# A change to a kernel

A Trainium2 kernel in Tile for eight cores. Each change is traced through the code before it is run; then its result is given, and at the end why.

## The inputs

From the reference program:

~~~python
kernel_name = 'mk_prb_d2_jaxref_r8_179cee'
~~~

The reference program's inputs, by name, type and shape, before any split over the cores:

~~~text
L0_attn_x: bfloat16 [4, 1024, 128]
L0_attn_w_kv_down: bfloat16 [128, 128]
L0_attn_w_kv_up: bfloat16 [128, 2048]
L0_attn_w_q: bfloat16 [128, 1024]
L0_attn_w_out: bfloat16 [1024, 128]
L0_ffn_w_gate: bfloat16 [352, 128]
L0_ffn_w_up: bfloat16 [352, 128]
L0_ffn_w_down: bfloat16 [128, 352]
L1_attn_wq: bfloat16 [128, 128]
L1_attn_bq: bfloat16 [128]
L1_attn_wk: bfloat16 [128, 128]
L1_attn_bk: bfloat16 [128]
L1_attn_wv: bfloat16 [128, 128]
L1_attn_bv: bfloat16 [128]
L1_attn_wo: bfloat16 [128, 128]
L1_attn_bo: bfloat16 [128]
L1_attn_rel_bias: bfloat16 [32, 16]
L1_ffn_W1: bfloat16 [512, 128]
L1_ffn_b1: bfloat16 [512]
L1_ffn_W2: bfloat16 [128, 512]
L1_ffn_b2: bfloat16 [128]
~~~

## The kernel

This version passes the check below.

~~~python
import numpy as np
from concourse import bass, mybir
from concourse.libnrt import (
    PhysicalAddress,
    get_dma_mask_from_physical,
    logical_to_physical_core_id,
    TRN2_NUM_CORES_PER_NODE as NODE,
)
AF = mybir.ActivationFunctionType
ALU = mybir.AluOpType
AX = mybir.AxisListType
F32, F16, BF, U32, I32 = (mybir.dt.float32, mybir.dt.float16, mybir.dt.bfloat16, mybir.dt.uint32, mybir.dt.int32)
GROUPS = [list(range(8))]
NEG = -1.0e30
S8 = float(np.sqrt(8.0))
EXPMASK = 0x7F800000
SHIFT = 25.0
RC_HI, RC_LO = 1e27, 1e-35
def input_shard_spec():
    b = ("core_a", "core_b")
    return {
        "L0_attn_x": (b, None, None),
        "L0_attn_w_q": (None, "hbm"),
        "L0_attn_w_out": ("hbm", None),
        "L0_ffn_w_gate": ("hbm", None),
        "L0_ffn_w_up": ("hbm", None),
        "L0_ffn_w_down": (None, "hbm"),
    }
def _phys(arm, rank):
    base = arm.logical - arm.logical % 8
    return logical_to_physical_core_id((base + rank) % NODE, arm.node_id_4, trn_type="TRN2")
def _route(arm, dst_rank):
    pd = _phys(arm, dst_rank)
    return dict(
        dma_engine_mask=get_dma_mask_from_physical(arm.pa.phys % NODE, pd),
        pid=PhysicalAddress.from_phys(pd).pnc,
        routing_id=arm.pa.rid,
    )
def _n_engines(arm, src, dst):
    return bin(get_dma_mask_from_physical(_phys(arm, src), _phys(arm, dst))).count("1")
def _buckets():
    r = np.arange(-127, 257)
    n = r
    nf = np.maximum(n, 1).astype(np.float32)
    large = 16 + (np.log(nf / np.float32(16)) / np.float32(np.log(8.0)) * np.float32(16)).astype(np.int32)
    large = np.minimum(large, 31)
    return np.maximum(np.where(n < 16, n, large), 0)
def kernel(tc, ins, outs):
    nc = tc.nc
    out = outs[0]
    mm = nc.tensor.matmul
    V, A, G = nc.vector, nc.scalar, nc.gpsimd
    import ml_dtypes
    eye = np.eye(128)
    kk, qq = np.meshgrid(np.arange(128), np.arange(128), indexing="ij")
    mT = np.where(kk > qq, NEG, 0.0)
    c_f32 = nc.inline_tensor(eye.astype(np.float32), name="c_eye32")
    c_f16 = nc.inline_tensor(eye.astype(np.float16), name="c_eye16")
    c_flip = nc.inline_tensor(eye[::-1].astype(np.float16), name="c_flip")
    c_bf = nc.inline_tensor(np.concatenate([eye, mT, mT.T], 1).astype(ml_dtypes.bfloat16), name="c_bf")
    sel = np.zeros((128, 8, 128))
    for p in range(2):
        for h in range(8):
            sel[64 * p + h, h, :] = 1.0
    c_sel = nc.inline_tensor(sel.astype(np.float16), name="c_sel")
    bk = _buckets()
    oh = (np.arange(32)[:, None] == bk[None, :]).astype(np.float32)
    oh[31, :] -= 1.0
    c_oh = nc.inline_tensor(oh.astype(ml_dtypes.bfloat16), name="c_oh")
    qL = np.zeros((5, 4, 4, 32))
    kL = np.zeros((5, 4, 4, 32))
    kL[0, :, :, 8] = 1.0
    for r in range(4):
        qL[1 + r, :, :, 9 + r] = S8
    qR = np.zeros((2, 5, 512))
    kR = np.zeros((5, 1024))
    qR[:, 0] = 1.0
    kR[0] = 1.0
    for r in range(3):
        qR[:, 1 + r, : 128 * (r + 1)] = 1.0
        kR[1 + r, 128 * (r + 1) : 128 * (r + 2)] = 1.0
    qR[0, 4] = 1.0
    kR[4, 512:] = 1.0
    c_qL = nc.inline_tensor(qL.reshape(5, 512).astype(np.float16), name="c_qL")
    c_kL = nc.inline_tensor(kL.reshape(5, 512).astype(np.float16), name="c_kL")
    c_qR = nc.inline_tensor(qR.reshape(10, 512).astype(np.float16), name="c_qR")
    c_kR = nc.inline_tensor(kR.astype(np.float16), name="c_kR")
    hf = np.zeros((2, 128, 1), np.float32)
    hf[1] = 1.0
    c_hf = nc.inline_tensor(hf.reshape(256, 1), name="c_hf")
    from contextlib import ExitStack
    with ExitStack() as es:
        cp = es.enter_context(tc.sbuf_pool(name="cp", bufs=1))
        wk2 = es.enter_context(tc.sbuf_pool(name="wk2", bufs=2))
        dr = es.enter_context(tc.tile_pool(name="dr", bufs=1, space=bass.MemoryType.DRAM))
        def T(shape, dt, name, tag=None):
            return cp.tile(shape, dt, name=name, tag=tag or name)
        pid_s = nc.sync.partition_id()
        h_s = pid_s % 2
        pid_v = nc.vector.partition_id()
        h_v = pid_v % 2
        xb = T([128, 8, 128], BF, "xb")
        xsrc = ins["L0_attn_x"][:, :, :].rearrange("b (t p) c -> p (b t) c", p=128)
        nc.sync.dma_start(out=xb[:, 0:4, :], in_=xsrc[:, 0:4, :])
        nc.scalar.dma_start(out=xb[:, 4:8, :], in_=xsrc[:, 4:8, :])
        id16 = T([128, 128], F16, "id16")
        nc.scalar.dma_start(out=id16[:], in_=c_f16[:, :])
        wkvd = T([128, 128], BF, "wkvd")
        nc.scalar.dma_start(out=wkvd[:], in_=ins["L0_attn_w_kv_down"][:, :])
        wq0 = T([128, 512], BF, "wq0")
        nc.scalar.dma_start(out=wq0[:], in_=ins["L0_attn_w_q"][:, :])
        wkv = T([128, 2, 512], BF, "wkv")
        wsrc = ins["L0_attn_w_kv_up"]
        nc.sync.dma_start(out=wkv[:, 0, :], in_=wsrc[:, bass.ds(h_s * 512, 512)])
        nc.sync.dma_start(out=wkv[:, 1, :], in_=wsrc[:, bass.ds(h_s * 512 + 1024, 512)])
        cbf = T([128, 3, 128], BF, "cbf")
        nc.sync.dma_start(out=cbf[:], in_=c_bf[:, :].rearrange("p (a b) -> p a b", a=3))
        idbf, mskT, mskN = cbf[:, 0, :], cbf[:, 1, :], cbf[:, 2, :]
        csel = T([128, 8, 128], F16, "csel")
        nc.sync.dma_start(out=csel[:], in_=c_sel[:, :, :])
        id32 = T([128, 128], F32, "id32")
        nc.sync.dma_start(out=id32[:], in_=c_f32[:, :])
        wgu = T([88, 4, 128], BF, "wgu")
        nc.sync.dma_start(out=wgu[:, 0:2, :], in_=ins["L0_ffn_w_gate"][:, :].rearrange("(a p) c -> p a c", p=88))
        nc.sync.dma_start(out=wgu[:, 2:4, :], in_=ins["L0_ffn_w_up"][:, :].rearrange("(a p) c -> p a c", p=88))
        wdn = T([128, 176], BF, "wdn")
        nc.sync.dma_start(out=wdn[:], in_=ins["L0_ffn_w_down"][:, :])
        wo0 = T([128, 4, 128], BF, "wo0")
        nc.sync.dma_start(out=wo0[:], in_=ins["L0_attn_w_out"][:, :].rearrange("(c p) n -> p c n", p=128))
        wl1raw = {}
        for nm in ("wq", "wk", "wv", "wo"):
            wl1raw[nm] = T([128, 128], BF, "l1" + nm)
            nc.sync.dma_start(out=wl1raw[nm][:], in_=ins["L1_attn_" + nm][:, :])
        rb = T([32, 16], BF, "rb")
        nc.sync.dma_start(out=rb[:], in_=ins["L1_attn_rel_bias"][:, :])
        coh = T([32, 384], BF, "coh")
        nc.sync.dma_start(out=coh[:], in_=c_oh[:, :])
        flip = T([128, 128], F16, "flip")
        nc.sync.dma_start(out=flip[:], in_=c_flip[:, :])
        hfl = T([128, 1], F32, "hfl")
        nc.sync.dma_start(out=hfl[:], in_=c_hf[bass.ds(h_s * 128, 128), :])
        qLt = T([5, 4, 4, 32], F16, "qLt")
        kLt = T([5, 4, 4, 32], F16, "kLt")
        qRt = T([5, 512], F16, "qRt")
        kRt = T([5, 1024], F16, "kRt")
        bqk = T([1, 2, 128], BF, "bqk")
        nc.sync.dma_start(out=qLt[:].rearrange("r a b c -> r (a b c)"), in_=c_qL[:, :])
        nc.sync.dma_start(out=kLt[:].rearrange("r a b c -> r (a b c)"), in_=c_kL[:, :])
        nc.sync.dma_start(out=qRt[:], in_=c_qR[bass.ds(h_s * 5, 5), :])
        nc.sync.dma_start(out=kRt[:], in_=c_kR[:, :])
        nc.sync.dma_start(out=bqk[:, 0, :], in_=ins["L1_attn_bq"][:].unsqueeze(0))
        nc.sync.dma_start(out=bqk[:, 1, :], in_=ins["L1_attn_bk"][:].unsqueeze(0))
        wt1 = T([128, 4, 128], BF, "w1w")
        nc.sync.dma_start(out=wt1[:], in_=ins["L1_ffn_W1"][:, :].rearrange("(c p) n -> p c n", p=128))
        wt2 = T([128, 4, 128], BF, "w2w")
        nc.sync.dma_start(out=wt2[:], in_=ins["L1_ffn_W2"][:, :].rearrange("p (c n) -> p c n", c=4))
        b1 = T([128, 4], BF, "b1")
        bvc = T([128, 1], BF, "bvc")
        bob2 = T([1, 2, 128], BF, "bob2")
        with nc.allow_non_contiguous_dma(reason="bias columns"):
            nc.sync.dma_start(out=b1[:], in_=ins["L1_ffn_b1"][:].rearrange("(c p) -> p c", p=128))
            nc.sync.dma_start(out=bvc[:], in_=ins["L1_attn_bv"][:].unsqueeze(1))
        nc.sync.dma_start(out=bob2[:, 0, :], in_=ins["L1_attn_bo"][:].unsqueeze(0))
        nc.sync.dma_start(out=bob2[:, 1, :], in_=ins["L1_ffn_b2"][:].unsqueeze(0))
        rx = T([128, 8, 128], F16, "rx")
        gat = T([128, 8, 4, 128], BF, "gat")
        G.memset(gat[:], 0.0)
        ones32 = T([128, 128], F32, "ones32")
        G.memset(ones32[:], 1.0)
        mneg = [T([128, 128], F16, f"mneg{i}") for i in range(2)]
        for i in range(2):
            G.memset(mneg[i][:], 0.0)
        v0 = T([128, 8, 8, 65], F16, "v0")
        G.memset(v0[:, :, :, 64:65], 1.0)
        def ln_stats(src, n, nm):
            st = T([128, n, 6], F32, nm + "st")
            mv = T([128, n, 2], F32, nm + "mv")
            for t in range(n):
                V.bn_stats(out=st[:, t, :], in_=src(t))
                V.bn_aggr(out=mv[:, t, :], in_=st[:, t, :])
            v = T([128, n], F32, nm + "v")
            V.tensor_scalar(out=v[:], in0=mv[:, :, 1], scalar1=1e-5, scalar2=None, op0=ALU.add)
            yi = T([128, n], I32, nm + "yi")
            V.tensor_scalar(out=yi[:], in0=v[:].bitcast(I32), scalar1=1, scalar2=None, op0=ALU.arith_shift_right)
            V.tensor_scalar(out=yi[:], in0=yi[:], scalar1=-1.0, scalar2=float(0x5F3759DF), op0=ALU.mult, op1=ALU.add)
            cur = yi[:].bitcast(F32)
            a = T([128, n], F32, nm + "a")
            for it in range(3):
                r = T([128, n], F32, f"{nm}r{it}")
                V.scalar_tensor_tensor(out=a[:], in0=cur, scalar=-0.5, in1=cur, op0=ALU.mult, op1=ALU.mult)
                V.tensor_tensor(out=a[:], in0=a[:], in1=v[:], op=ALU.mult)
                V.scalar_tensor_tensor(out=r[:], in0=a[:], scalar=1.5, in1=cur, op0=ALU.add, op1=ALU.mult)
                cur = r[:]
            return mv, r
        def quant(x3, P, nb, out3, nm):
            am = T([P, nb], F32, nm + "am")
            V.tensor_reduce(out=am[:], in_=x3, axis=AX.X, op=ALU.max, apply_absolute_value=True)
            sc = T([P, nb], F32, nm + "sc")
            V.tensor_scalar(out=sc[:], in0=am[:], scalar1=float(np.float32(1.0 / 6.0)), scalar2=1e-12, op0=ALU.mult, op1=ALU.max)
            rc = T([P, nb], F32, nm + "rc")
            V.tensor_scalar(out=rc[:], in0=sc[:], scalar1=1.0 + 2.0**-22, scalar2=None, op0=ALU.mult)
            V.reciprocal(rc[:], rc[:])
            y = wk2.tile([P, nb, 16], F32, tag="qy", name=nm + "y")
            bc = lambda ap: ap.unsqueeze(2).to_broadcast([P, nb, 16])
            G.tensor_tensor(out=y[:], in0=x3, in1=bc(rc[:]), op=ALU.mult)
            K = wk2.tile([P, nb, 16], F32, tag="qK", name=nm + "K")
            V.tensor_scalar(out=K[:].bitcast(U32), in0=y[:].bitcast(U32), scalar1=EXPMASK, scalar2=None, op0=ALU.bitwise_and)
            V.tensor_scalar(out=K[:], in0=K[:], scalar1=1.0, scalar2=1.5 * 2.0**22, op0=ALU.max, op1=ALU.mult)
            V.tensor_tensor(out=y[:], in0=y[:], in1=K[:], op=ALU.add)
            V.tensor_tensor(out=y[:], in0=y[:], in1=K[:], op=ALU.subtract)
            G.tensor_tensor(out=out3, in0=y[:], in1=bc(sc[:]), op=ALU.mult)
        blk = lambda i: slice(128 * i, 128 * i + 128)
        with tc.collective(replica_groups=GROUPS, shared_outs=[rx[:], gat[:]], sems=5) as cc:
            l0 = ExitStack()
            order = lambda: tc.manual_schedule(engines={mybir.EngineType.PE})
            ps0 = l0.enter_context(tc.psum_pool(name="ps0", bufs=2))
            pp0 = l0.enter_context(tc.sbuf_pool(name="pp0", bufs=5))
            def big(name):
                return ps0.tile([128, 1024], F32, tag="st", bufs=3, name=name)
            def small(name, dt=F32):
                return ps0.tile([128, 512 if dt == F32 else 1024], dt, tag="m", bufs=2, name=name)
            xn = T([128, 8, 128], F32, "xn", "x32")
            xn16 = T([128, 8, 128], F16, "xn16", "x16")
            xnT = T([128, 1024], F16, "xnT", "xT")
            latT = T([128, 1024], F16, "latT")
            qT = T([128, 4, 1024], F16, "qT", "qT")
            kT = T([128, 4, 1024], F16, "kT", "kT")
            oT = T([128, 8, 512], F16, "oT")
            tx = T([128, 8, 128], F16, "tx")
            xs = T([128, 8, 128], F32, "xs")
            rcs = T([128, 8, 8], F32, "rcs")
            stats = {}
            def ln0(n):
                stats[n] = mv, r = ln_stats(lambda t: xb[:, 4 * n + t, :], 4, f"ln0{n}")
                for t in range(4):
                    V.tensor_scalar(out=xn16[:, 4 * n + t, :], in0=xb[:, 4 * n + t, :], scalar1=mv[:, t, 0:1], scalar2=r[:, t : t + 1], op0=ALU.subtract, op1=ALU.mult)
                for t in range(4):
                    G.tensor_scalar(out=xn[:, 4 * n + t, :], in0=xb[:, 4 * n + t, :], scalar1=mv[:, t, 0:1], scalar2=r[:, t : t + 1], op0=ALU.subtract, op1=ALU.mult)
            def front_a(n):
                s = slice(512 * n, 512 * n + 512)
                pt = small("pxT", F16)
                for t in range(4):
                    nc.tensor.transpose(pt[:, blk(t)], xn16[:, 4 * n + t, :], id16[:])
                A.copy(out=xnT[:, s], in_=pt[:, 0:512])
                p = small("plat")
                mm(p[:], wkvd[:], xnT[:, s], start=True, stop=True)
                pq = []
                for c in (0, 2):
                    pq.append(big("pq"))
                    for d in range(2):
                        mm(pq[-1][:, 512 * d : 512 * d + 512], wq0[:, blk(c + d)], xnT[:, s], start=True, stop=True)
                V.tensor_copy(latT[:, s], p[:])
                for c in (0, 2):
                    A.mul(qT[:, c : c + 2, s], pq[c // 2][:].rearrange("p (c n) -> p c n", c=2), 0.125)
            def front_k(n):
                s = slice(512 * n, 512 * n + 512)
                for c in (0, 2):
                    p = big("pk")
                    for d in range(2):
                        mm(p[:, 512 * d : 512 * d + 512], wkv[:, 0, blk(c + d)], latT[:, s], start=True, stop=True)
                    (V.tensor_copy if c == 0 or n else A.copy)(out=kT[:, c : c + 2, s], in_=p[:].rearrange("p (c n) -> p c n", c=2))
            def front_v(n):
                for t in (4 * n, 4 * n + 2):
                    p = big("pv")
                    for d in range(2):
                        mm(p[:, 512 * d : 512 * d + 512], latT[:, blk(t + d)], wkv[:, 1, :], start=True, stop=True)
                    (V.tensor_copy if t % 4 else A.copy)(out=v0[:, t : t + 2, :, 0:64], in_=p[:].rearrange("p (t h d) -> p t h d", t=2, h=8))
            def rows(par):
                return slice(64 * par, 64 * par + 64)
            def normalise(j, po, par, hs):
                V.reciprocal(rcs[:, j, 4 * par : 4 * par + 4], po[:, :, 64])
                V.tensor_tensor(out=o16s[j][:].rearrange("p a b d -> p (a b) d")[:, hs, :], in0=po[:, :, 0:64], in1=rcs[:, j, 4 * par : 4 * par + 4].unsqueeze(2).to_broadcast([128, 4, 64]), op=ALU.mult)
            o16s = {}
            def true_tile(j):
                mt = true_max(j)
                true_exp(j, mt)
            def true_banks(j, par):
                hs = [2 * c + par for c in range(4)]
                off = [(h, i) for h in hs for i in range(j)]
                return [[(h, j) for h in hs]] + [off[4 * b : 4 * b + 4] for b in range(len(off) // 4)]
            def true_max(j):
                mp = wk2.tile([128, 8, 8], F32, tag="mp", name="mp")
                for b in range(j + 1):
                    for par in range(2):
                        bl = true_banks(j, par)[b]
                        tl = big("s")
                        if b == 0:
                            mm(tl[:, 0:512], idbf, mskN.unsqueeze(1).to_broadcast([128, 4, 128]), start=True, stop=False)
                        for n, (h, i) in enumerate(bl):
                            mm(tl[:, blk(n)], qT[rows(par), h // 2, blk(j)], kT[rows(par), h // 2, blk(i)], start=(b > 0 and n == 0), stop=(n == 3))
                        t3 = tl[:, 0:512].rearrange("p (n k) -> p n k", n=4)
                        if b == 0:
                            V.tensor_reduce(out=mp[:, par::2, j], in_=t3, axis=AX.X, op=ALU.max)
                        else:
                            for n, (h, i) in enumerate(bl):
                                V.tensor_reduce(out=mp[:, h, i : i + 1], in_=tl[:, blk(n)], axis=AX.X, op=ALU.max)
                mg = mneg[j % 2]
                V.tensor_reduce(out=mg[:, 0:8], in_=mp[:, :, 0 : j + 1], axis=AX.X, op=ALU.max, negate=True)
                V.tensor_copy(mg[:, 64:72], mg[:, 0:8])
                return mg
            def true_exp(j, mg):
                o16s[j] = wk2.tile([128, 2, 4, 64], F16, tag="o16", name="o16")
                p = small("pm", F16)
                nc.tensor.transpose(p[:, 0:128], mg[:], id16[:])
                mt = wk2.tile([128, 128], F16, tag="mt", name="mt")
                V.tensor_copy(mt[:], p[:, 0:128])
                for par in range(2):
                    po = small("po")
                    po3 = po[:, 0:260].rearrange("p (h d) -> p h d", h=4)
                    pus = {}
                    for b in range(j + 1):
                        bl = true_banks(j, par)[b]
                        tl = big("st")
                        if b == 0:
                            mm(tl[:, 0:512], idbf, mskT.unsqueeze(1).to_broadcast([128, 4, 128]), start=True, stop=False)
                        for n, (h, i) in enumerate(bl):
                            mm(tl[:, blk(n)], kT[rows(par), h // 2, blk(i)], qT[rows(par), h // 2, blk(j)], start=(b > 0 and n == 0), stop=False)
                        for n, (h, i) in enumerate(bl):
                            mm(tl[:, blk(n)], csel[rows(par), h, :], mt[rows(par), :], start=False, stop=(n == 3))
                        pu = wk2.tile([128, 512], BF, tag="put", bufs=8, name="put")
                        A.activation(pu[:], tl[:, 0:512], AF.Exp)
                        for n in range(4):
                            pus[bl[n]] = pu[:, blk(n)]
                    for c in range(4):
                        h = 2 * c + par
                        for i in range(j + 1):
                            mm(po3[:, c, :], pus[(h, i)], v0[:, i, h, :], start=(i == 0), stop=(i == j))
                    normalise(j, po3, par, slice(par, 8, 2))
                transpose_o(j)
                return mt
            def transpose_o(j):
                p = small("poT", F16)
                for c in range(4):
                    nc.tensor.transpose(p[:, blk(c)], o16s[j][:, c // 2, 2 * (c % 2) : 2 * (c % 2) + 2, :].rearrange("p a b -> p (a b)") , id16[:])
                V.tensor_copy(oT[:, j, :], p[:, 0:512])
            pend = []
            pos = {}
            def unit(j, c):
                w = 128 * (j + 1)
                tl = [big("st") for _ in range(2)]
                for i in range(j + 1):
                    for par in range(2):
                        mm(tl[par][:, blk(i)], kT[rows(par), c, blk(i)], qT[rows(par), c, blk(j)], start=(i % 4 == 0), stop=(i % 4 == 3 or i == j))
                pu = pp0.tile([128, 2, w], BF, tag="pu", name="pu")
                for par in range(2):
                    h = 2 * c + par
                    A.activation(pu[:, par, :], tl[par][:, 0:w], AF.Exp, bias=nb[:, h : h + 1])
                G.affine_select(out=pu[:, :, 128 * j : w], in_=pu[:, :, 128 * j : w], pattern=[[0, 2], [1, 128]], compare_op=ALU.is_ge, fill=0.0, base=0, channel_multiplier=-1)
                pend.append((j, c, pu))
            def drain(n=0):
                while len(pend) > n:
                    j, c, pu = pend.pop(0)
                    if c == 0:
                        o16s[j] = wk2.tile([128, 2, 4, 64], F16, tag="o16", name="o16")
                    if c % 2 == 0:
                        pos[j] = small("po")
                    po3 = pos[j][:, 0:260].rearrange("p (h d) -> p h d", h=4)
                    for par in range(2):
                        h = 2 * c + par
                        for i in range(j + 1):
                            mm(po3[:, 2 * (c % 2) + par, :], pu[:, par, blk(i)], v0[:, i, h, :], start=(i == 0), stop=(i == j))
                    if c % 2:
                        a = c // 2
                        normalise(j, po3, a, slice(4 * a, 4 * a + 4))
                    if c == 3:
                        late.append(j)
            late = []
            def attend(*todo):
                for j, c, *work in todo:
                    unit(j, c)
                    drain(1)
                    for w in work:
                        w()
                    if late and late[0] < j and c:
                        transpose_o(late.pop(0))
            def finish0(j):
                pf = small("pf")
                for c in range(4):
                    mm(pf[:, 0:128], oT[:, j, blk(c)], wo0[:, c, :], start=(c == 0), stop=False)
                for a in range(2):
                    mm(pf[:, 0:128], hqT[:, a, blk(j)], wdT[:, a, :], start=False, stop=(a == 1))
                V.tensor_copy(tx[:, j, :], pf[:, 0:128])
                G.tensor_tensor(out=xs[:, j, :], in0=xb[:, j, :], in1=tx[:, j, :], op=ALU.add)
            wguq = T([88, 4, 128], F32, "wguq")
            wguT = T([128, 352], F32, "wguT")
            wdq = T([128, 176], F16, "wdq")
            wdT = T([88, 2, 128], F16, "wdT")
            def ffn_wq():
                quant(wgu[:].rearrange("p a (n s) -> p (a n) s", s=16), 88, 32, wguq[:].rearrange("p a (n s) -> p (a n) s", s=16), "qwg")
                quant(wdn[:].rearrange("p (n s) -> p n s", s=16), 128, 11, wdq[:].rearrange("p (n s) -> p n s", s=16), "qwd")
            def ffn_wt():
                p = small("pwg")
                for a in range(4):
                    nc.tensor.transpose(p[:, 88 * a : 88 * a + 88], wguq[:, a, :], id32[0:88, 0:88])
                V.tensor_copy(wguT[:], p[:, 0:352])
                p = small("pwd", F16)
                for a in range(2):
                    nc.tensor.transpose(p[0:88, blk(a)], wdq[:, 88 * a : 88 * a + 88], id16[:])
                V.tensor_copy(wdT[:], p[0:88, 0:256].rearrange("p (a b) -> p a b", a=2))
            hqT = T([88, 2, 1024], F16, "hqT")
            fx = {}
            def ffn_x(n):
                xq = fx["xq", n] = wk2.tile([128, 4, 128], F32, tag="xq", bufs=1, name="xq")
                quant(xn[:, 4 * n : 4 * n + 4, :].rearrange("p a (n s) -> p (a n) s", s=16), 128, 32, xq[:].rearrange("p a (n s) -> p (a n) s", s=16), f"qx{n}")
            def ffn_xt(n):
                xqT = fx["xqT", n] = wk2.tile([128, 512], F32, tag="xqT", bufs=1, name="xqT")
                p = small("pxq")
                for t in range(4):
                    nc.tensor.transpose(p[:, blk(t)], fx["xq", n][:, t, :], id32[:])
                V.tensor_copy(xqT[:], p[:])
                fx["hid", n] = wk2.tile([128, 4, 176], F32, tag="hid", bufs=1, name="hid")
            def ffn_gu(n, t):
                xqT, hid = fx["xqT", n], fx["hid", n]
                p = big("pgu")
                p3 = p[:].rearrange("p (t n) -> p t n", t=2)
                for d in range(2):
                    mm(p3[:, d, 0:352], xqT[:, blk(t + d)], wguT[:], start=True, stop=True)
                th = wk2.tile([128, 2, 176], F32, tag="th", name="th")
                A.activation(th[:], p3[:, :, 0:176], AF.Tanh, scale=0.5)
                sg = wk2.tile([128, 2, 176], F32, tag="sg", name="sg")
                V.scalar_tensor_tensor(out=sg[:], in0=th[:], scalar=1.0, in1=p3[:, :, 0:176], op0=ALU.add, op1=ALU.mult)
                V.scalar_tensor_tensor(out=hid[:, t : t + 2, :], in0=sg[:], scalar=0.5, in1=p3[:, :, 176:352], op0=ALU.mult, op1=ALU.mult)
            def ffn_h(n):
                hq = fx["hq", n] = wk2.tile([128, 4, 176], F16, tag="hq", bufs=1, name="hq")
                quant(fx["hid", n][:].rearrange("p a (n s) -> p (a n) s", s=16), 128, 44, hq[:].rearrange("p a (n s) -> p (a n) s", s=16), f"qh{n}")
            def ffn_ht(n):
                for a in range(2):
                    p = small("phq", F16)
                    for t in range(4):
                        nc.tensor.transpose(p[0:88, blk(t)], fx["hq", n][:, t, 88 * a : 88 * a + 88], id16[:])
                    V.tensor_copy(hqT[:, a, 512 * n : 512 * n + 512], p[0:88, 0:512])
            wl1 = {}
            def l1_weights():
                for nm in ("wq", "wk", "wv", "wo"):
                    p = small("pw" + nm, BF)
                    nc.tensor.transpose(p[:, 0:128], wl1raw[nm][:], idbf)
                    if nm in ("wq", "wk"):
                        wt = T([128, 4, 4, 32], BF, "t" + nm)
                        G.memset(wt[:], 0.0)
                        V.tensor_copy(wt[:, :, :, 0:8], p[:, 0:128].rearrange("p (g i d) -> p g i d", g=4, i=4))
                    else:
                        wt = T([128, 128], BF, "t" + nm)
                        V.tensor_copy(wt[:], p[:, 0:128])
                    wl1[nm] = wt
            tab = T([128, 16, 2, 128], F16, "tab")
            tabx = T([128, 16, 128], F16, "tabx")
            def l1_tables():
                p = small("pvec")
                mm(p[0:16, 0:384], rb[:], coh[:], start=True, stop=True)
                vec = T([16, 384], F16, "vec")
                V.tensor_copy(vec[:], p[0:16, 0:384])
                vd = dr.tile([16, 384], F16, name="vd")
                nc.sync.dma_start(out=vd[:], in_=vec[:])
                with nc.allow_non_contiguous_dma(reason="Toeplitz"):
                    for b_, x0 in ((0, 0), (1, 128)):
                        src = bass.AP(tensor=vd[:].tensor, offset=vd[:].offset + x0, ap=[[1, 128], [384, 16], [1, 128]])
                        nc.sync.dma_start(out=tab[:, :, b_, :], in_=src)
                    for r in range(4):
                        nc.sync.dma_start(
                            out=kLt[1 + r : 2 + r, :, :, 9 + r : 10 + r].rearrange("r g i o -> r (g i) o"),
                            in_=vd[:, 0:1].unsqueeze(0),
                        )
                G.tensor_scalar(out=tabx[:], in0=tab[:, :, 1, :], scalar1=hfl[:, 0:1], scalar2=1.0, op0=ALU.mult, op1=ALU.mult)
                G.tensor_copy(qLt[0:1, :, :, 0:8], bqk[:, 0, :].rearrange("r (g i d) -> r g i d", g=4, i=4))
                G.tensor_copy(kLt[0:1, :, :, 0:8], bqk[:, 1, :].rearrange("r (g i d) -> r g i d", g=4, i=4))
            def ternary(w, nm):
                s1 = T([128, 1], F32, nm + "s1")
                V.tensor_reduce(out=s1[:], in_=w[:].rearrange("p a b -> p (a b)"), axis=AX.X, op=ALU.add, apply_absolute_value=True)
                p = small("pt" + nm)
                mm(p[:, 0:1], ones32[:], s1[:], start=True, stop=True)
                th = T([128, 2], F32, nm + "th")
                V.tensor_scalar(out=th[:, 0:1], in0=p[:, 0:1], scalar1=1.0 / 65536.0, scalar2=1e-8, op0=ALU.mult, op1=ALU.max)
                V.tensor_scalar(out=th[:, 0:1], in0=th[:, 0:1], scalar1=0.5, scalar2=None, op0=ALU.mult)
                V.tensor_scalar(out=th[:, 1:2], in0=th[:, 0:1], scalar1=-1.0, scalar2=None, op0=ALU.mult)
                a = T([128, 4, 128], BF, nm + "a")
                V.tensor_scalar(out=a[:], in0=w[:], scalar1=th[:, 0:1], scalar2=None, op0=ALU.is_gt)
                V.scalar_tensor_tensor(out=a[:], in0=w[:], scalar=th[:, 1:2], in1=a[:], op0=ALU.is_lt, op1=ALU.subtract)
                p = small("pu" + nm, BF)
                for c in range(4):
                    nc.tensor.transpose(p[:, blk(c)], a[:, c, :], idbf)
                wt = T([128, 4, 128], BF, nm + "t")
                V.tensor_scalar(out=wt[:].rearrange("p a b -> p (a b)"), in0=p[:, 0:512], scalar1=-1.0, scalar2=None, op0=ALU.mult)
                return wt
            wts = {}
            def l1_consts():
                b1f = wts["b1f"] = T([128, 4], F32, "b1f")
                G.tensor_copy(b1f[:], b1[:])
                p = small("pcr")
                mm(p[0:1, 0:128], bvc[:], wl1["wo"][:], start=True, stop=True)
                crow = wts["crow"] = T([1, 128], F32, "crow")
                V.tensor_tensor(out=crow[:], in0=p[0:1, 0:128], in1=bob2[:, 0, :], op=ALU.add)
                V.tensor_tensor(out=crow[:], in0=crow[:], in1=bob2[:, 1, :], op=ALU.add)
            nb = T([128, 8], F32, "nb")
            with order():
                ln0(0)
                front_a(0)
                front_k(0)
                mg0 = true_max(0)
                front_v(0)
                ln0(1)
                mt0 = true_exp(0, mg0)
                cmin = T([8, 1], F32, "cmin")
                V.tensor_reduce(out=cmin[:], in_=mt0[0:8, :], axis=AX.X, op=ALU.min)
                dg = T([8, 8], F32, "dg")
                V.tensor_scalar(out=dg[:], in0=id32[0:8, 0:8], scalar1=cmin[:, 0:1], scalar2=None, op0=ALU.mult)
                p = small("pcb")
                mm(p[:, 0:8], ones32[0:8, :], dg[:], start=True, stop=True)
                V.tensor_scalar(out=nb[:], in0=p[:, 0:8], scalar1=SHIFT, scalar2=None, op0=ALU.add)
                front_a(1)
                ffn_wq()
                ffn_x(0)
                attend((1, 0), (1, 1), (1, 2), (1, 3), (2, 0), (2, 1), (2, 2), (2, 3))
                front_k(1)
                attend((3, 0), (3, 1, ffn_wt), (3, 2, lambda: ffn_xt(0)), (3, 3))
                front_v(1)
                attend(
                    (4, 0, lambda: ffn_gu(0, 0)),
                    (4, 1, lambda: ffn_gu(0, 2)),
                    (4, 2, lambda: ffn_h(0), lambda: ffn_x(1)),
                    (4, 3, l1_weights),
                    (5, 0, l1_tables),
                    (5, 1),
                    (5, 2, lambda: ffn_ht(0)),
                    (5, 3, lambda: ffn_xt(1)),
                    (6, 0, lambda: ffn_gu(1, 0)),
                    (6, 1, lambda: ffn_gu(1, 2)),
                    (6, 2, lambda: ffn_h(1), lambda: finish0(0), lambda: finish0(1)),
                    (6, 3, lambda: finish0(2), lambda: finish0(3)),
                    (7, 0, lambda: wts.update(w1=ternary(wt1, "w1"))),
                    (7, 1, lambda: wts.update(w2=ternary(wt2, "w2"))),
                    (7, 2, l1_consts, lambda: ffn_ht(1)),
                    (7, 3, lambda: finish0(4), lambda: finish0(5)),
                )
                finish0(6)
                drain()
                transpose_o(7)
                finish0(7)
            w1t, w2t, b1f, crow = wts["w1"], wts["w2"], wts["b1f"], wts["crow"]
            ext = T([128, 2], F32, "ext")
            V.tensor_reduce(out=ext[:, 0:1], in_=rcs[:].rearrange("p a b -> p (a b)"), axis=AX.X, op=ALU.max)
            V.tensor_reduce(out=ext[:, 1:2], in_=rcs[:].rearrange("p a b -> p (a b)"), axis=AX.X, op=ALU.min)
            bad = T([128, 1], F32, "bad")
            V.tensor_scalar(out=bad[:], in0=ext[:, 0:1], scalar1=RC_HI, scalar2=None, op0=ALU.is_gt)
            V.scalar_tensor_tensor(out=bad[:], in0=ext[:, 1:2], scalar=RC_LO, in1=bad[:], op0=ALU.is_lt, op1=ALU.add)
            p = small("pbad")
            mm(p[0:1, 0:1], bad[:], ones32[:, 0:1], start=True, stop=True)
            nbad = T([1, 1], I32, "nbad")
            V.tensor_copy(nbad[:], p[0:1, 0:1])
            rv = nc.values_load(nbad[0:1, 0:1], min_val=0, max_val=256)
            with tc.If(rv > 0):
                for j in range(1, 8):
                    true_tile(j)
                    finish0(j)
            for arm in tc.SwitchCoreId([mybir.EngineType.Pool], n=4 * NODE):
                cc.remote_dma(rx[:], tx[:], remote_sem=cc.sems[0], **_route(arm, (arm.logical % 8) ^ 1))
            cc.wait_inc(cc.sems[0], 16, acquire=[rx[:]])
            l0.close()
            ps1 = es.enter_context(tc.psum_pool(name="ps1", bufs=1, reuse_waits="tile"))
            pp1 = es.enter_context(tc.sbuf_pool(name="pp1", bufs=8))
            def big1(name="d"):
                return ps1.tile([128, 1024], F32, tag="d", bufs=3, name=name)
            def misc(name, dt=F32):
                return ps1.tile([128, 512 if dt == F32 else 1024], dt, tag="m", bufs=1, name=name)
            x1 = T([128, 8, 128], F32, "x1", "x32")
            V.tensor_tensor(out=x1[:, 0:4, :], in0=xs[:, bass.ds(h_v * 4, 4), :], in1=rx[:, bass.ds(h_v * 4, 4), :], op=ALU.add)
            V.tensor_tensor(out=x1[:, 4:8, :], in0=xs[:, bass.ds(4 - h_v * 4, 4), :], in1=rx[:, bass.ds(4 - h_v * 4, 4), :], op=ALU.add)
            xm16 = T([128, 8, 128], F16, "xm16", "x16")
            xmT = T([128, 1024], F16, "xmT", "xT")
            q1 = T([128, 4, 512], F16, "q1")
            k1 = T([128, 4, 1024], F16, "k1", "kT")
            v1 = T([128, 8, 16, 32], F16, "v1", "qT")
            G.memset(v1[:], 0.0)
            G.memset(v1[:, :, :, 8:9], 1.0)
            g1 = T([128, 4, 512], BF, "g1")
            mpad = [T([128, 2, 4, 32], F16, f"mpad{i}") for i in range(2)]
            for i in range(2):
                G.memset(mpad[i][:], 0.0)
            qaug = {}
            def ln1(n):
                mv, r = ln_stats(lambda t: x1[:, 4 * n + t, :], 4, f"ln1{n}")
                for t in range(4):
                    V.tensor_scalar(out=xm16[:, 4 * n + t, :], in0=x1[:, 4 * n + t, :], scalar1=mv[:, t, 0:1], scalar2=r[:, t : t + 1], op0=ALU.subtract, op1=ALU.mult)
                pt = misc("pxmT", F16)
                for t in range(4):
                    nc.tensor.transpose(pt[:, blk(t)], xm16[:, 4 * n + t, :], id16[:])
                A.copy(out=xmT[:, 512 * n : 512 * n + 512], in_=pt[:, 0:512])
            def proj_q(g):
                p = misc("pq1")
                mm(p[:], wl1["wq"][:, g].rearrange("p a b -> p (a b)"), xmT[:, 0:512], start=True, stop=False)
                mm(p[:], qLt[:, g].rearrange("p a b -> p (a b)"), qRt[:], start=False, stop=True)
                A.mul(q1[:, g, :], p[:], 1.0 / S8)
            def proj_k(g):
                p = big1("pk1")
                for n in range(2):
                    s = slice(512 * n, 512 * n + 512)
                    mm(p[:, s], wl1["wk"][:, g].rearrange("p a b -> p (a b)"), xmT[:, s], start=True, stop=False)
                    mm(p[:, s], kLt[:, g].rearrange("p a b -> p (a b)"), kRt[:, s], start=False, stop=True)
                if g == 0:
                    A.copy(out=k1[:, g, 0:512], in_=p[:, 0:512])
                    V.tensor_copy(k1[:, g, 512:1024], p[:, 512:1024])
                else:
                    A.copy(out=k1[:, g, :], in_=p[:])
            def ffn1(c):
                p = big1("ph1")
                for d in range(2):
                    mm(p[:, 512 * d : 512 * d + 512], w1t[:, c + d, :], xmT[:, 0:512], start=True, stop=True)
                for d in range(2):
                    A.activation(g1[:, c + d, :], p[:, 512 * d : 512 * d + 512], AF.Gelu, bias=b1f[:, c + d : c + d + 1])
            def values1():
                p = big1("pv1")
                for t in range(8):
                    mm(p[:, blk(t)], xmT[:, blk(t)], wl1["wv"][:], start=(t % 4 == 0), stop=(t % 4 == 3))
                A.copy(out=v1[:, :, :, 0:8], in_=p[:].rearrange("p (t h d) -> p t h d", t=8, h=16))
            def rw(i):
                return slice(32 * i, 32 * i + 32)
            def sub(t, h):
                return tab[:, h, 1, :] if t else tabx[:, h, :]
            steps = [(tp, g) for tp in range(2) for g in range(4)]
            dlist = [(s_, tt, i0, n) for s_ in range(8) for tt in range(2) for i0 in (0, 2) for n in range(2)]
            alist = [(s_, kk, i0) for s_ in range(8) for kk in range(4) for i0 in (0, 2)]
            mps, pts, po1, o16s1 = {}, {}, {}, {}
            def maxes(d):
                s_, tt, i0, n = d
                tp, g = steps[s_]
                t = 2 * tp + tt
                if (tt, i0, n) == (0, 0, 0):
                    mps[s_] = wk2.tile([128, 2, 4, 2], F32, tag="mp1", name="mp1")
                tl = big1()
                bd = {t: "d", (t - 1) % 8: "s"}
                hit = [k for k in bd if k // 4 == n]
                def scores():
                    for u in range(2):
                        mm(tl[:, 512 * u : 512 * u + 512], q1[rw(i0 + u), g, blk(t)], k1[rw(i0 + u), g, 512 * n : 512 * n + 512], start=True, stop=(not hit))
                def band():
                    for u in range(2):
                        h = 4 * g + i0 + u
                        for m, k in enumerate(hit):
                            tb = tab[:, h, 0, :] if bd[k] == "d" else sub(t, h)
                            mm(tl[:, 512 * u + 128 * (k % 4) : 512 * u + 128 * (k % 4) + 128], tb, flip[:], start=False, stop=(m == len(hit) - 1))
                    V.tensor_reduce(out=mps[s_][:, tt, i0 : i0 + 2, n], in_=tl[:].rearrange("p (u k) -> p u k", u=2), axis=AX.X, op=ALU.max)
                return scores, band
            def augment(s_):
                tp, g = steps[s_]
                md = mpad[s_ % 2]
                V.tensor_reduce(out=md[:, :, :, 8], in_=mps.pop(s_)[:], axis=AX.X, op=ALU.max, negate=True)
                p = misc("pma")
                mm(p[:, 0:256], id16[:], q1[:, g, 256 * tp : 256 * tp + 256], start=True, stop=False)
                for tt in range(2):
                    mm(p[:, blk(tt)], md[:, tt].rearrange("p a b -> p (a b)"), id16[:], start=False, stop=(tt == 1))
                qa = qaug[s_] = wk2.tile([128, 256], F16, tag="qa", bufs=3, name="qa")
                A.copy(out=qa[:], in_=p[:, 0:256])
            def exps(a):
                s_, kk, i0 = a
                tp, g = steps[s_]
                t0 = 2 * tp
                qa = qaug[s_]
                tl = big1()
                todo = []
                for u in range(2):
                    h = 4 * g + i0 + u
                    for e in range(2):
                        k = 2 * kk + e
                        o = tl[:, 512 * u + 256 * e : 512 * u + 256 * e + 256]
                        if k == t0:
                            todo.append((u, o, flip[:], tab[:, h].rearrange("p a b -> p (a b)")))
                        elif k == t0 + 1:
                            todo.append((u, o[:, 128:256], flip[:], tab[:, h, 0, :]))
                        elif k == (t0 - 1) % 8:
                            todo.append((u, o[:, 0:128], flip[:], sub(t0, h)))
                def scores():
                    for e in range(2):
                        k = 2 * kk + e
                        for u in range(2):
                            mm(tl[:, 512 * u + 256 * e : 512 * u + 256 * e + 256], k1[rw(i0 + u), g, blk(k)], qa[rw(i0 + u), :], start=(e == 0), stop=(e == 1 and not todo))
                def band():
                    for n, (u, o, l, r_) in enumerate(todo):
                        mm(o, l, r_, start=False, stop=all(x[0] != u for x in todo[n + 1 :]))
                    pu = pp1.tile([128, 1024], BF, tag="pu1", name="pu1")
                    A.activation(pu[:], tl[:], AF.Exp)
                    for u in range(2):
                        for e in range(2):
                            pts[s_, i0 + u, 2 * kk + e] = pu[:, 512 * u + 256 * e : 512 * u + 256 * e + 256]
                return scores, band
            def values(s_, kk):
                g = steps[s_][1]
                if s_ % 2 == 0 and kk == 0:
                    po1[s_ // 2] = ps1.tile([128, 512], F32, tag="o", bufs=1, name="po1")
                o = po1[s_ // 2][:, 256 * (s_ % 2) : 256 * (s_ % 2) + 256]
                for e in range(2):
                    k = 2 * kk + e
                    for i in range(4):
                        mm(o[rw(i), :], v1[:, k, 4 * g + i, :], pts.pop((s_, i, k)), start=(k == 0), stop=(k == 7), tile_position=(0, 32 * i))
            oTs = {}
            def out_a(s_):
                o = po1[s_ // 2][:, 256 * (s_ % 2) : 256 * (s_ % 2) + 256]
                oTs[s_] = wk2.tile([128, 256], BF, tag="oTs", name="oTs")
                A.copy(out=oTs[s_][:], in_=o)
            def out_b(s_):
                tp, g = steps[s_]
                if g == 0:
                    o16s1[tp] = wk2.tile([128, 2, 16, 8], F16, tag="o161", name="o161")
                p = misc("poT1", BF)
                for tt in range(2):
                    nc.tensor.transpose(p[:, blk(tt)], oTs[s_][:, blk(tt)], idbf)
                p4 = p[:, 0:256].rearrange("p (t i d) -> p t i d", t=2, i=4)
                rc = wk2.tile([128, 2, 4], F32, tag="rc1", name="rc1")
                V.reciprocal(rc[:], p4[:, :, :, 8])
                V.tensor_tensor(out=o16s1[tp][:, :, 4 * g : 4 * g + 4, :], in0=p4[:, :, :, 0:8], in1=rc[:].unsqueeze(3).to_broadcast([128, 2, 4, 8]), op=ALU.mult)
            def fin1(tp):
                o16 = o16s1.pop(tp)
                p = misc("poT2", F16)
                for tt in range(2):
                    nc.tensor.transpose(p[:, blk(tt)], o16[:, tt].rearrange("p a b -> p (a b)"), id16[:])
                oT1 = wk2.tile([128, 256], F16, tag="oT1", name="oT1")
                A.copy(out=oT1[:], in_=p[:, 0:256])
                pf = misc("pf1")
                for tt in range(2):
                    t = 2 * tp + tt
                    o = pf[:, blk(tt)]
                    for c in range(4):
                        mm(o, g1[:, c, blk(t)], w2t[:, c, :], start=(c == 0), stop=False)
                    mm(o, ones32[0:1, :], crow[:], start=False, stop=False)
                    mm(o, oT1[:, blk(tt)], wl1["wo"][:], start=False, stop=True)
                y = T([128, 256], BF, f"y{tp}")
                V.tensor_tensor(out=y[:], in0=pf[:, 0:256], in1=x1[:, 2 * tp : 2 * tp + 2, :].rearrange("p a b -> p (a b)"), op=ALU.add)
                return y
            def send(tp, y):
                for arm in tc.SwitchCoreId([mybir.EngineType.Pool], n=4 * NODE):
                    rank = arm.logical % 8
                    cc.remote_dma(gat[:, rank, 2 * tp : 2 * tp + 2, :], y[:].rearrange("p (a b) -> p a b", a=2), remote_sem=cc.sems[1 + tp], **_route(arm, 0))
                    if rank == 0:
                        cc.wait_inc(cc.sems[1 + tp], sum(_n_engines(arm, r, 0) for r in range(8)), acquire=[gat[:]])
                for tt in range(2):
                    (nc.sync, nc.scalar)[tt].dma_start(
                        out=out[:, :, :].rearrange("b (h t p) c -> p (b h) t c", h=2, p=128)[:, :, 2 * tp + tt, :],
                        in_=gat[:, :, 2 * tp + tt, :],
                    )
            LEAD = 10
            with order():
                for n in range(2):
                    ln1(n)
                proj_q(0)
                proj_k(0)
                def lead(d):
                    for w in maxes(dlist[d]):
                        w()
                    if d % 8 == 7:
                        augment(d // 8)
                fill = [lambda: ffn1(0), lambda: ffn1(2), values1, lambda: proj_q(1), lambda: proj_k(1), lambda: proj_q(2), lambda: proj_k(2), lambda: proj_q(3), lambda: proj_k(3)]
                for d in range(LEAD):
                    lead(d)
                    if fill:
                        fill.pop(0)()
                ys = {}
                for n in range(len(alist) + 5):
                    if n < len(alist):
                        work = [exps(alist[n])]
                        d = n + LEAD
                        if d < len(dlist):
                            work.append(maxes(dlist[d]))
                        for sc, _ in work:
                            sc()
                        for _, bn in work:
                            bn()
                        if d < len(dlist) and d % 8 == 7:
                            augment(d // 8)
                    m = n - 2
                    if m >= 0 and m < len(alist) and m % 2 == 1:
                        values(alist[m][0], alist[m][1])
                        if m % 8 == 7:
                            out_a(m // 8)
                    m = n - 4
                    if m >= 0 and m % 8 == 7 and m < len(alist):
                        out_b(m // 8)
                        if steps[m // 8][1] == 3:
                            ys[steps[m // 8][0]] = fin1(steps[m // 8][0])
            for tp in range(2):
                send(tp, ys[tp])
~~~

## The check

Each version is built for the chip and then run in the instruction-level simulator with its race detector on. The run must end, and the outputs must be finite and agree with the reference within bounds. A version can fail by a data race, a semaphore race, a deadlock, NaN or inf, wrong values, a read of memory that it has not written, or a refusal by the build. The simulator fills memory that was never written with NaN and refuses most reads of bytes that still belong to an earlier tile. Tile gives a tile its slot at its first write; tiles of one tag take their slots in the order in which the code first writes them, while other ready work may be reordered; a deadlock over slots is found when the kernel is built. The race detector takes semaphore waits and drains, with what follows from them, as order. Queue order serves between TensorE's matmuls and transposes, except in the row-tile case below; on another engine it does not order a compute instruction's write after an earlier compute instruction's read, whatever the distance. It also counts as data races, when nothing orders them, two engines on one PSUM bank and 32-partition quadrant, reads included; two matmuls from different row tiles of one tiling mode into one bank and quadrant; and two Pool instructions in which different Q7 cores both read or both write the same 16 partitions, the cores being counted from each operand's start partition. A wait on an engine's compute instruction covers its earlier compute instructions. Most reads of SBUF or PSUM bytes last written under another tensor's name are refused, padding included.

## Change 1, to the kernel above

~~~diff
--- before.py
+++ after.py
@@ -164,7 +164,6 @@
         nc.sync.dma_start(out=bob2[:, 1, :], in_=ins["L1_ffn_b2"][:].unsqueeze(0))
         rx = T([128, 8, 128], F16, "rx")
         gat = T([128, 8, 4, 128], BF, "gat")
-        G.memset(gat[:], 0.0)
         ones32 = T([128, 128], F32, "ones32")
         G.memset(ones32[:], 1.0)
         mneg = [T([128, 128], F16, f"mneg{i}") for i in range(2)]
@@ -172,6 +171,12 @@
             G.memset(mneg[i][:], 0.0)
         v0 = T([128, 8, 8, 65], F16, "v0")
         G.memset(v0[:, :, :, 64:65], 1.0)
+        v1 = T([128, 8, 16, 32], F16, "v1")
+        G.memset(v1[:], 0.0)
+        G.memset(v1[:, :, :, 8:9], 1.0)
+        mpad = [T([128, 2, 4, 32], F16, f"mpad{i}") for i in range(2)]
+        for i in range(2):
+            G.memset(mpad[i][:], 0.0)
         def ln_stats(src, n, nm):
             st = T([128, n, 6], F32, nm + "st")
             mv = T([128, n, 2], F32, nm + "mv")
@@ -185,7 +190,7 @@
             V.tensor_scalar(out=yi[:], in0=yi[:], scalar1=-1.0, scalar2=float(0x5F3759DF), op0=ALU.mult, op1=ALU.add)
             cur = yi[:].bitcast(F32)
             a = T([128, n], F32, nm + "a")
-            for it in range(3):
+            for it in range(2):
                 r = T([128, n], F32, f"{nm}r{it}")
                 V.scalar_tensor_tensor(out=a[:], in0=cur, scalar=-0.5, in1=cur, op0=ALU.mult, op1=ALU.mult)
                 V.tensor_tensor(out=a[:], in0=a[:], in1=v[:], op=ALU.mult)
@@ -210,6 +215,9 @@
             V.tensor_tensor(out=y[:], in0=y[:], in1=K[:], op=ALU.subtract)
             G.tensor_tensor(out=out3, in0=y[:], in1=bc(sc[:]), op=ALU.mult)
         blk = lambda i: slice(128 * i, 128 * i + 128)
+        def warm(o):
+            n = o.shape[-1]
+            mm(o, wq0[:, 0:128], wq0[:, 0:n], start=True, stop=True)
         with tc.collective(replica_groups=GROUPS, shared_outs=[rx[:], gat[:]], sems=5) as cc:
             l0 = ExitStack()
             order = lambda: tc.manual_schedule(engines={mybir.EngineType.PE})
@@ -272,7 +280,11 @@
                 V.tensor_tensor(out=o16s[j][:].rearrange("p a b d -> p (a b) d")[:, hs, :], in0=po[:, :, 0:64], in1=rcs[:, j, 4 * par : 4 * par + 4].unsqueeze(2).to_broadcast([128, 4, 64]), op=ALU.mult)
             o16s = {}
             def true_tile(j):
-                mt = true_max(j)
+                mg = true_max(j)
+                p = small("pm", F16)
+                nc.tensor.transpose(p[:, 0:128], mg[:], id16[:])
+                mt = wk2.tile([128, 128], F16, tag="mt", name="mt")
+                V.tensor_copy(mt[:], p[:, 0:128])
                 true_exp(j, mt)
             def true_banks(j, par):
                 hs = [2 * c + par for c in range(4)]
@@ -298,12 +310,8 @@
                 V.tensor_reduce(out=mg[:, 0:8], in_=mp[:, :, 0 : j + 1], axis=AX.X, op=ALU.max, negate=True)
                 V.tensor_copy(mg[:, 64:72], mg[:, 0:8])
                 return mg
-            def true_exp(j, mg):
+            def true_exp(j, mt):
                 o16s[j] = wk2.tile([128, 2, 4, 64], F16, tag="o16", name="o16")
-                p = small("pm", F16)
-                nc.tensor.transpose(p[:, 0:128], mg[:], id16[:])
-                mt = wk2.tile([128, 128], F16, tag="mt", name="mt")
-                V.tensor_copy(mt[:], p[:, 0:128])
                 for par in range(2):
                     po = small("po")
                     po3 = po[:, 0:260].rearrange("p (h d) -> p h d", h=4)
@@ -327,7 +335,6 @@
                             mm(po3[:, c, :], pus[(h, i)], v0[:, i, h, :], start=(i == 0), stop=(i == j))
                     normalise(j, po3, par, slice(par, 8, 2))
                 transpose_o(j)
-                return mt
             def transpose_o(j):
                 p = small("poT", F16)
                 for c in range(4):
@@ -338,6 +345,7 @@
             def unit(j, c):
                 w = 128 * (j + 1)
                 tl = [big("st") for _ in range(2)]
+                warm(tl[0][:, 0:512])
                 for i in range(j + 1):
                     for par in range(2):
                         mm(tl[par][:, blk(i)], kT[rows(par), c, blk(i)], qT[rows(par), c, blk(j)], start=(i % 4 == 0), stop=(i % 4 == 3 or i == j))
@@ -491,25 +499,31 @@
                 V.tensor_tensor(out=crow[:], in0=p[0:1, 0:128], in1=bob2[:, 0, :], op=ALU.add)
                 V.tensor_tensor(out=crow[:], in0=crow[:], in1=bob2[:, 1, :], op=ALU.add)
             nb = T([128, 8], F32, "nb")
-            with order():
+            with tc.manual_schedule(engines={mybir.EngineType.PE, mybir.EngineType.DVE, mybir.EngineType.Activation}):
                 ln0(0)
                 front_a(0)
+                ln0(1)
                 front_k(0)
                 mg0 = true_max(0)
-                front_v(0)
-                ln0(1)
-                mt0 = true_exp(0, mg0)
+                p = small("pm", F16)
+                nc.tensor.transpose(p[:, 0:128], mg0[:], id16[:])
+                mt0 = wk2.tile([128, 128], F16, tag="mt", name="mt")
+                V.tensor_copy(mt0[:], p[:, 0:128])
                 cmin = T([8, 1], F32, "cmin")
                 V.tensor_reduce(out=cmin[:], in_=mt0[0:8, :], axis=AX.X, op=ALU.min)
                 dg = T([8, 8], F32, "dg")
                 V.tensor_scalar(out=dg[:], in0=id32[0:8, 0:8], scalar1=cmin[:, 0:1], scalar2=None, op0=ALU.mult)
+                front_v(0)
                 p = small("pcb")
                 mm(p[:, 0:8], ones32[0:8, :], dg[:], start=True, stop=True)
                 V.tensor_scalar(out=nb[:], in0=p[:, 0:8], scalar1=SHIFT, scalar2=None, op0=ALU.add)
+                true_exp(0, mt0)
+            with order():
+                attend((1, 0), (1, 1))
                 front_a(1)
                 ffn_wq()
                 ffn_x(0)
-                attend((1, 0), (1, 1), (1, 2), (1, 3), (2, 0), (2, 1), (2, 2), (2, 3))
+                attend((1, 2), (1, 3), (2, 0), (2, 1), (2, 2), (2, 3))
                 front_k(1)
                 attend((3, 0), (3, 1, ffn_wt), (3, 2, lambda: ffn_xt(0)), (3, 3))
                 front_v(1)
@@ -568,13 +582,7 @@
             xmT = T([128, 1024], F16, "xmT", "xT")
             q1 = T([128, 4, 512], F16, "q1")
             k1 = T([128, 4, 1024], F16, "k1", "kT")
-            v1 = T([128, 8, 16, 32], F16, "v1", "qT")
-            G.memset(v1[:], 0.0)
-            G.memset(v1[:, :, :, 8:9], 1.0)
             g1 = T([128, 4, 512], BF, "g1")
-            mpad = [T([128, 2, 4, 32], F16, f"mpad{i}") for i in range(2)]
-            for i in range(2):
-                G.memset(mpad[i][:], 0.0)
             qaug = {}
             def ln1(n):
                 mv, r = ln_stats(lambda t: x1[:, 4 * n + t, :], 4, f"ln1{n}")
@@ -668,6 +676,7 @@
                         elif k == (t0 - 1) % 8:
                             todo.append((u, o[:, 0:128], flip[:], sub(t0, h)))
                 def scores():
+                    warm(tl[:, 0:384])
                     for e in range(2):
                         k = 2 * kk + e
                         for u in range(2):
@@ -737,6 +746,9 @@
                     )
             LEAD = 10
             with order():
+                w = big1("warm")
+                for n in range(20):
+                    warm(w[:, 0:512])
                 for n in range(2):
                     ln1(n)
                 proj_q(0)
~~~

### Trace

1. The hunks, in order.
- `G.memset(gat[:], 0.0)` is deleted; `gat` is 128 x 8 x 4 x 128 BF, 8192 bytes per partition, a shared output.
- `v1` and `mpad` with their memsets move to the start; `v1` leaves tag `qT` for its own tag.
- Newton steps in `ln_stats` go from 3 to 2.
- `warm(o)` is new: one K=128 matmul of `wq0` into `o`.
- The transpose to `mt` leaves `true_exp` and goes to its two callers.
- `unit` warms `tl[0]`; `exps` warms `tl[:, 0:384]`; a PSUM tile `warm` of tag `d` takes 20 matmuls.
- The first block is scheduled by hand on PE, DVE and Activation, with `ln0(1)`, `front_v(0)` and `true_exp(0, mt0)` reordered.
- `front_a(1)`, `ffn_wq`, `ffn_x(0)` come after units (1,0) and (1,1).

2. `gat`: who writes it now? The only remaining writer is `cc.remote_dma(gat[:, rank, 2 * tp : 2 * tp + 2, :], ..., **_route(arm, 0))`. The destination is rank 0 in every arm. With tp=0 and ranks 0 to 7, slots [0..7, 0:2] of rank 0 are written; with tp=1, [0..7, 2:4]. Rank 0 has the full tile, and its wait sums `_n_engines(arm, r, 0)` over 8 senders and acquires `gat`. Nothing writes `gat` on ranks 1 to 7.

3. Who reads it? `in_=gat[:, :, 2 * tp + tt, :]` stands after the `SwitchCoreId` loop, at the indentation of `for tt`, with no test of rank. So all eight cores issue these DMAs: tp=0 reads t=0 and 1, tp=1 reads t=2 and 3. On ranks 1 to 7 all 8192 bytes per partition are read with no writer. Before the change the memset gave those bytes zeros. `gat` has its own tag in `cp` with bufs=1, so no earlier tile stands behind it: the bytes are never-written ones, NaN in the simulator, and these DMAs read them for `out` on seven cores. Whether `out` of those cores is compared is not printed; zeros there could hardly match a full result, so perhaps only rank 0's values count. The read itself is still of unwritten memory.

4. Does `gat` lose its slot by having no early write? `rx` is also in `shared_outs` with no local write before the collective, so an address comes from elsewhere.

5. `v1`: does the move cost too much? Tag `qT` was 4 x 1024 x 2 = 8192 bytes and `v1` is 8 x 16 x 32 x 2 = 8192, so growth is 8 KiB. A rough sum gives `cp` about 132 KB, `wk2` about 41 KB, and `pp0` 5 x 4096 = 20 KB: about 193 KB. `pp1`, 16 KB, comes after `l0.close()`. The SBUF page of the Trainium skill leaves about 208 KiB, so some 20 KB remain. All of `v1` is zeroed, column 8 set to one, then `A.copy(out=v1[:, :, :, 0:8]` follows. Each byte has a writer under the name `v1`.

6. `mpad`: same name and shape, written by the Pool memset over the whole tile, then column 8 by `augment`. Fully covered before the transposing matmul.

7. Newton with two steps: the start is off by about 3.4%, then about 0.17%, then about 5e-6. A row factor cancels in `quant`, because the block maximum scales with it; elsewhere F16 is coarser. The values hold.

8. `warm` in `unit`, j=1, c=0: `tl[0][:, 0:512]` is one bank, M=128, N=512, BF operands, K=128. It sets the bits of all 512 columns. Could later matmuls add onto it? The first real one has i=0, `start=True`, M=128, so it clears the whole bank on four quadrants; i=1 with `start=False` finds its bits clear and overwrites. At j=7, i=4 opens the second bank, which was never warmed. No junk survives in the columns that are read.

9. Row tiles: `warm` uses all 128 rows and the score matmul into `tl[0]` uses rows 0 to 63. The race rule counts different row tiles of one tiling mode; these are two modes, and par=1 goes to `tl[1]`. Order is by the queue: the tensor engine page of the Trainium skill states that MATMULs start and complete in program order.

10. `warm` in `exps`: 384 columns of bank 0 of `tl`. For u=0, e=0 `start=True` clears that bank; e=1 overwrites columns 256 to 511. Bank 1 (u=1) has its own `start=True`. `todo` matmuls add afterwards, as meant. The first-write order of tag `d` is unchanged, since `exps` scores come before `maxes` scores.

11. The `warm` tile: 20 matmuls with start and stop set, no reader. It is tag `d`, 3 x 2 banks, plus `m` 1 and `o` 1: 8 banks. Its release hangs on PE writes only, so it holds up nobody.

12. The three-engine block: can in-order queues and slots form a cycle? Tag `m` has 2 slots: pxT and plat are consumed inside `front_a`; pm by `V.tensor_copy(mt0[:], ...)`; pcb by the `nb` line; po, po, poT inside `true_exp`. Tag `st`, 3 slots: pq, pq, then pk, pk, s, s, pv, pv, each with its reader earlier than the next but two. Every release precedes the need in program order, so there is no cycle.

13. `attend((1, 0), (1, 1))` then `front_a(1)`: after unit (1,1) `attend` calls `drain(1)`, which pops (1,0) and takes `pos[1] = small("po")`. Its reader, `normalise`, comes only after (1,1) is drained, behind `front_a(1)` on PE. pxT takes the second `m` slot and is freed by `A.copy(out=xnT`; plat then needs a slot while po is live. Slots come from a free pool, so plat takes pxT's; its matmul needs that very copy anyway. It proceeds.

14. `mt0`: written in full from `p[:, 0:128]`, read by `cmin` and by `mt[rows(par), :]`. Rows outside 0:8 and 64:72 are zeros from `mneg`. `true_tile` makes the same tile. `nb` is written before `unit` reads it.

15. Weighing: compute, PSUM, slots and order hold. The one fault is the lost fill of `gat`: on ranks 1 to 7 the final DMAs read bytes no instruction writes, on every schedule. It would show as a read of unwritten memory, or else as NaN in `out`; it could go unseen only if those cores' reads and outputs are not examined. The forecast is a failure by a read of never-written memory.

Verdict before the run: it reads memory that it has not written, or goes out of bounds (chance of passing: 35 in 100).

### Result

The version read memory that it had not written, or went out of bounds.

~~~text
concourse.bass_interp.WorkerFailure: Worker process crashed during simulation: 3 (exit code 1), 4 (exit code 1), 5 (exit code 1), 6 (exit code 1), 7 (exit code 1), 8 (exit code 1)
Worker 3 raised RuntimeError: Attempt to read data for sbuf tensor gat_170 (id: 36) accessed memory that's uninitialized
(The other workers' errors are in this exception's `raised`, and on stderr.)
~~~

## Trying a fix

Steps 2, 3 and 15 found this: `sbuf tensor gat_170 (id: 36)` is `gat`, unwritten outside rank 0. Worker 3's error is printed; those of workers 4 to 8 are left out. The deleted memset is the fault; restoring it covers every core's output reads.

~~~diff
--- before.py
+++ after.py
@@ -165,4 +165,5 @@
         rx = T([128, 8, 128], F16, "rx")
         gat = T([128, 8, 4, 128], BF, "gat")
+        G.memset(gat[:], 0.0)
         ones32 = T([128, 128], F32, "ones32")
         G.memset(ones32[:], 1.0)
~~~

The memset gives all 8192 bytes per partition of `gat` a writer on each core, before the collective opens, as in the passing version. It adds no space, since the tile was already there. The crash may have hidden a race or a value error from the two Newton steps, the warming matmuls or the hand-ordered block; the trace found none of these, so a pass is likely. Chance of passing: 87 in 100.

The patched version passed the check.

The run confirms that one local write of `gat` on each core closes the refused read, and no second fault showed. The patch cures the fault: every byte that the output DMAs read now has a writer. It gives up one part of the change, the deleted fill. A rank test around those DMAs is another place, untested, and would leave seven cores' `out` unwritten. The patched version was not run on a chip.

## Why change 1 failed

The deciding rule is the check's: most reads of memory that the version has not written are refused, a DMA's read of an SBUF source among them, as the message on `gat` shows. Before the change the Pool memset protected the output DMAs on every core. The wait cannot replace it, since only rank 0's arm announces a count, and padding that count on the other cores brings them no data.

The fill makes the bytes defined but not a result: by the code, seven cores still send out zeros, and the pass suggests that their `out` is not compared. On a chip (not run), without the fill, those cores would send whatever their SBUF held, while rank 0's tile is filled by all eight senders either way.

The trace in hindsight. Steps 2 and 3 decided it and hold. Recounted: 8 x 4 x 128 x 2 = 8192 bytes for `gat`, and 8 x 16 x 32 x 2 = 8192 for `v1`; the PSUM tags of the second half fill 8 banks. Step 7 is too wide where it says that a row factor cancels in `quant`: it cancels in the rounded quotient, but the last line multiplies by `sc`, so the output keeps the factor; at 5e-6 the bounds still held. Step 12's list of `st` tiles leaves out the two of `true_exp(0, mt0)`, which its conclusion survives.

Step 15's doubt between a refusal and NaN in `out` is settled: the read itself was refused. Step 3's seven cores follow from the code; the message lists six workers, 3 to 8, and why a seventh is absent is not shown. In step 3, "perhaps only rank 0's values count" was a guess that the zero-filled passing versions make likely. The trace named no second fault, and the patched version, with the other hunks in place, showed none.

To carry over. When a change drops the initial fill of a gather buffer that remote sends complete on one rank only, check whether the reads after the core switch run on every core, and name a writer of those bytes, local or remote, on each of the others that reads them.
